# A change to a kernel

A Trainium2 kernel in raw Bass. Each change is traced through the code before it is run; then its result is given, and at the end why.

## The inputs

From the reference program:

~~~python
kernel_name = 'mk_adaln_d2_jaxref_r8_89d2e4'
~~~

The reference program's inputs, by name, type and shape:

~~~text
L0_attn_inputs: float32 [1, 2048, 128]
L0_attn_WQ: float32 [128, 128]
L0_attn_WK: float32 [128, 128]
L0_attn_WV: float32 [128, 128]
L0_ffn_Wr: float32 [128, 16]
L0_ffn_br: float32 [16]
L0_ffn_W1: float32 [16, 128, 512]
L0_ffn_b1: float32 [16, 512]
L0_ffn_W2: float32 [16, 512, 128]
L0_ffn_b2: float32 [16, 128]
L0_c: float32 [1, 128]
L0_wmod: float32 [128, 768]
L1_attn_W_qkvb: float32 [3088, 128]
L1_attn_W_o: float32 [128, 1024]
L1_attn_ln_g: float32 [128]
L1_attn_ln_b: float32 [128]
L1_ffn_gate_w: float32 [128, 16]
L1_ffn_gate_b: float32 [16]
L1_ffn_w1: float32 [16, 128, 176]
L1_ffn_b1: float32 [16, 176]
L1_ffn_w3: float32 [16, 128, 176]
L1_ffn_b3: float32 [16, 176]
L1_ffn_w2: float32 [16, 176, 128]
L1_ffn_b2: float32 [16, 128]
L1_ffn_sw1: float32 [128, 352]
L1_ffn_sb1: float32 [352]
L1_ffn_sw3: float32 [128, 352]
L1_ffn_sb3: float32 [352]
L1_ffn_sw2: float32 [352, 128]
L1_ffn_sb2: float32 [128]
L1_c: float32 [1, 128]
L1_wmod: float32 [128, 768]
~~~

## The kernel

This version passes the check below. Parts that the changes do not touch are left out, as marked.

~~~python
import functools
from contextlib import ExitStack
import concourse.bass as bass
from concourse import mybir
ALU = mybir.AluOpType
ACT = mybir.ActivationFunctionType
AX_X = mybir.AxisListType.X
F32 = mybir.dt.float32
BF16 = mybir.dt.bfloat16
I32 = mybir.dt.int32
U32 = mybir.dt.uint32
P = 128
EPS = 1e-5
def after(eng, sem, n):
    if isinstance(n, int) and n <= 0:
        return
    eng.wait_ge(sem, n)
# ... lines 18 to 58 left out
def build(nc, x, WQ, WK, WV, Wr0, br0, W1, b1, W2, b2, c01, wmod0, wmod1,
# ... lines 60 to 62 left out
    NT = T // P
    E = Wr0.shape[1]
# ... lines 65 to 68 left out
    HS = sw1.shape[1]
    SC = [(a, min(P, HS - a)) for a in range(0, HS, P)]
# ... lines 71 to 88 left out
    with ExitStack() as ctx:
# ... lines 90 to 93 left out
        bank = ctx.enter_context(nc.psum_tensor("bank", [P, 8, 512], F32))
# ... lines 95 to 110 left out
        sw2s = sb("sw2s", [P, len(SC), D])
        sb13 = sb("sb13", [P, 2, len(SC)])
# ... lines 113 to 116 left out
        before = sb("before", [P, P], BF16)
# ... lines 118 to 126 left out
        mcol = sb("mcol", [P, 2, 4])
# ... lines 128 to 174 left out
        sh_silu = [big[:, sh_at + 512 * c:sh_at + 512 * (c + 1)] for c in range(len(SC))]
        sh_gated = [[big[:, sh_at + 512 * c:sh_at + 512 * (c + 1)]
                     for c in range(len(SC) * (1 + d), len(SC) * (2 + d))] for d in range(2)]
        last_rows = SC[-1][1]
# ... lines 179 to 185 left out
        def layer_norm(name, xn=None):
# ... lines 187 to 189 left out
            return {
# ... lines 191 to 196 left out
                "normed": sem(name + "_normed"),
# ... lines 198 to 201 left out
        def ln_moments(dve, n, t, b):
            dve.wait_ge(n["moments"], 2 * t + 1)
            settle(dve, passed)
            dve.bn_aggr(n["mv"][:, b, :], n["stats"][:, b % 2, :]).then_inc(n["moments"], 1)
        def ln_deviation(act, n, t, b):
            act.wait_ge(n["moments"], 2 * t + 2)
            act.activation(n["r"][:, b, 0:1], n["mv"][:, b, 1:2], ACT.Ln, bias=eps[:, :]).then_inc(n["rstd"], 1)
            act.wait_ge(n["rstd"], 2 * t + 1)
            act.activation(n["r"][:, b, 1:2], n["r"][:, b, 0:1], ACT.Exp, scale=-0.5).then_inc(n["rstd"], 1)
        def ln_scale(dve, n, src, t, b):
            dve.wait_ge(n["rstd"], 2 * t + 2)
            dve.tensor_scalar(n["xn"][b], src, n["mv"][:, b, 0:1], n["r"][:, b, 1:2],
                              ALU.subtract, ALU.mult).then_inc(n["normed"], 1)
        PICK, RANK, GATE = 10, 4, 4
        def router(layer, ln, scale_shift, logits_ps, rank_ps, xT_ps):
            n = f"router{layer}_"
            return {
                "layer": layer, "ln": ln, "ss": scale_shift,
                "logits_ps": logits_ps, "rank_ps": rank_ps, "xT_ps": xT_ps,
                "hb": sb(n + "hT", [P, 2, P]),
                "lg": sb(n + "lg", [P, 2, 2, E]),
                "top": sb(n + "top", [P, 2, 2, 8]),
                "ti": sb(n + "ti", [P, 2, 2, 8], U32),
                "tf": sb(n + "tf", [P, 2, 2, 2]),
                "hot": sb(n + "hot", [P, 2, 2, 2, E]),
                "pick": sb(n + "pick", [P, 2, 2, E], BF16),
                "dx": sb(n + "dx", [P, 2, 2 * E + 4]),
                "ex": sb(n + "ex", [P, 2, 2 * E + 4]),
                "se": sb(n + "se", [P, 2, 2, 2]),
                "rk": sb(n + "rk", [P, 2, 2, E]),
                "sel": sb(n + "sel", [P, 2, 2, 2, E]),
                "pf": sb(n + "pf", [P, 2, 4]),
                "at": sb(n + "at", [P, 2, 4], I32),
                "xT": sem(n + "xT"),
                "h": sem(n + "h"),
                "logits": sem(n + "logits"),
                "picked": sem(n + "picked"),
                "exps": sem(n + "exps"),
                "rank": sem(n + "rank"),
                "placed": sem(n + "placed"),
                "gated": sem(n + "gated"),
                "doubled": sem(n + "doubled"),
                "sent": [sem(n + f"sent{h}") for h in range(2)],
            }
        def wait_rows_sent(eng, r, t, b):
            if not (isinstance(t, int) and t < 4):
                eng.wait_ge(r["sent"][b // 2], 16 * (t - b))
        def pe_transpose(pe, r, t, b):
            pe.wait_ge(r["ln"]["normed"], t + 1)
            after(pe, r["h"], t)
            pe.transpose(r["xT_ps"], r["ln"]["xn"][b], ident[:, :]).then_inc(r["xT"], 1)
        def act_modulate(act, r, t, b):
            act.wait_ge(r["xT"], t + 1)
            after(act, r["logits"], t - 1)
            act.activation(r["hb"][:, b % 2, :], r["xT_ps"], ACT.Identity,
                           bias=r["ss"][0], scale=r["ss"][1]).then_inc(r["h"], 1)
        def pe_logits(pe, r, t, b):
            pe.wait_ge(r["h"], t + 1)
            pe.matmul(r["logits_ps"][:, b % 2, :], r["hb"][:, b % 2, :], Wr[:, r["layer"], :],
                      start=True, stop=True).then_inc(r["logits"], 1)
        def pick_parts(dve, r):
            def add_bias(t, h, g, k):
                dve.wait_ge(r["logits"], t + 1)
                dve.tensor_tensor(r["lg"][:, h, :, :], r["logits_ps"],
                                  brB[:, r["layer"], :].unsqueeze(1).to_broadcast([P, 2, E]),
                                  ALU.add).then_inc(r["picked"], 1)
            def largest(t, h, g, k):
                dve.wait_ge(r["picked"], k + 1)
                settle(dve, passed)
                for i in range(2):
                    dve.max(r["top"][:, h, i, :], r["lg"][:, h, i, :]).then_inc(r["picked"], 1)
            def indices(t, h, g, k):
                lg, top, dx = r["lg"][:, h, :, :], r["top"][:, h, :, :], r["dx"][:, h, :]
                dve.wait_ge(r["picked"], k + 3)
                settle(dve, passed)
                for i in range(2):
                    dve.max_index(r["ti"][:, h, i, :], top[:, i, :], lg[:, i, :]).then_inc(r["picked"], 1)
                after(dve, r["exps"], g - 1)
                dve.tensor_tensor(dx[:, 0:2 * E].rearrange("p (i e) -> p i e", i=2), lg,
                                  top[:, :, 0:1].to_broadcast([P, 2, E]), ALU.subtract).then_inc(r["picked"], 1)
                dve.tensor_tensor(dx[:, 2 * E:2 * E + 4].rearrange("p (i k) -> p i k", i=2), top[:, :, 0:2],
                                  top[:, :, 0:1].to_broadcast([P, 2, 2]), ALU.subtract).then_inc(r["picked"], 1)
            def as_float(t, h, g, k):
                dve.wait_ge(r["picked"], k + 5)
                dve.tensor_scalar(r["tf"][:, h, :, :], r["ti"][:, h, :, 0:2], 1.0, None, ALU.mult
                                  ).then_inc(r["picked"], 1)
            def one_hot(t, h, g, k):
                dve.wait_ge(r["picked"], k + 8)
                dve.tensor_tensor(r["hot"][:, h, :, :, :].rearrange("p i k e -> p (i k) e"),
                                  expert_id[:, :].unsqueeze(1).to_broadcast([P, 4, E]),
                                  r["tf"][:, h, :, :].rearrange("p i k -> p (i k)").unsqueeze(2)
                                  .to_broadcast([P, 4, E]), ALU.is_equal).then_inc(r["picked"], 1)
            def both(t, h, g, k):
                dve.wait_ge(r["picked"], k + 9)
                after(dve, r["rank"], g - 1)
                dve.tensor_tensor(r["pick"][:, h, :, :], r["hot"][:, h, :, 0, :], r["hot"][:, h, :, 1, :],
                                  ALU.add).then_inc(r["picked"], 1)
            return [of_group(part, PICK) for part in (add_bias, largest, indices, as_float, one_hot, both)]
# ... lines 300 to 304 left out
        def act_exps(act, r, t, b, q):
            if b % 2 == 0:
                return
            h, g = b // 2, 2 * q + b // 2
            act.wait_ge(r["picked"], PICK * g + 7)
            after(act, r["gated"], GATE * (g - 1))
            act.activation(r["ex"][:, h, :], r["dx"][:, h, :], ACT.Exp).then_inc(r["exps"], 1)
        def pe_rank(pe, r, t, b, q):
# ... lines 313 to 315 left out
            pe.wait_ge(r["picked"], PICK * (g + 1))
# ... lines 317 to 325 left out
        def place_parts(dve, r):
# ... lines 327 to 346 left out
                dve.reciprocal(r["se"][:, h, 1, :], r["se"][:, h, 0, :]).then_inc(r["gated"], 1)
            def stored(t, h, g, k):
                if not (isinstance(t, int) and t < 4):
                    dve.wait_ge(r["sent"][h], 16 * (t - 1 - 2 * h))
                dve.wait_ge(r["placed"], k + 4)
                dve.tensor_scalar(r["at"][:, h, :], r["pf"][:, h, :], 1.0, None, ALU.mult).then_inc(r["gated"], 1)
                dve.wait_ge(r["gated"], GATE * g + 2)
                dve.tensor_tensor(gates[:, r["layer"], bass.ds(t - 1, 2), :],
                                  r["ex"][:, h, 2 * E:2 * E + 4].rearrange("p (i k) -> p i k", i=2),
                                  r["se"][:, h, 1, :].unsqueeze(2).to_broadcast([P, 2, 2]),
                                  ALU.mult).then_inc(r["gated"], 1)
            return [of_group(part, RANK) for part in (by_expert, chosen, summed, stored)]
        def pool_double(pool, r, t, b):
            if r["layer"] == 0:
                wait_rows_sent(pool, r, t, b)
            pool.wait_ge(r["ln"]["normed"], t + 1)
            settle(pool, passed)
            if r["layer"] == 0:
                pool.tensor_copy(rows[:, b, :, 0:D], r["ln"]["xn"][b].unsqueeze(1).to_broadcast([P, TOPK, D])
                                 ).then_inc(r["doubled"], 1)
            else:
                pool.tensor_copy(rows[:, b, 1, 0:D], rows[:, b, 0, 0:D]).then_inc(r["doubled"], 1)
            pool.tensor_copy(rows[:, b, :, D:RW].rearrange("p k a -> p (k a)").bitcast(I32),
                             result_row[:, bass.ds(t, 1), :].rearrange("p a k -> p (a k)")).then_inc(r["doubled"], 1)
        def pool_send(pool, r, t, b, q):
            if b % 2 == 0:
                return
            h, g = b // 2, 2 * q + b // 2
            pool.wait_ge(r["gated"], GATE * g + 3)
            pool.wait_ge(r["doubled"], 2 * t + 2)
            settle(pool, passed)
            for i in range(2):
                for k in range(TOPK):
                    c = 2 * i + k
                    pool.indirect_dma_start(xs[r["layer"]], bass.IndirectOffsetOnAxis(r["at"][:, h, c:c + 1], 0),
                                            rows[:, b - 1 + i, k, :], None).then_inc(r["sent"][h], 16)
        normed = sb("normed_tokens", [P, 4, D])
        own = {2: [normed[:, b, :] for b in range(4)], 5: [rows[:, b, 0, 0:D] for b in range(4)]}
        ln1, ln2, ln3, ln4, ln5 = (layer_norm(f"ln{k}", own.get(k)) for k in range(1, 6))
        stats1 = sb("ln1_all_stats", [P, NT, 6])
        mv1, r1 = sb("ln1_all_mv", [P, NT, 2]), sb("ln1_all_r", [P, 2, NT])
        small = [bank[:, 6, 2 * E * i:2 * E * (i + 1)].rearrange("p (i e) -> p i e", i=2) for i in range(2)]
        router0 = router(0, ln2, (mcol[:, 0, 2:3], mcol[:, 0, 3:4]), *small,
                         bank[:, 5, 0:P])
        router1 = router(1, ln5, (mcol[:, 1, 2:3], mcol[:, 1, 3:4]), *small,
                         bank[:, 6, P:2 * P])
        turned1, beta = bank[:, 7, 0:P], bank[:, 7, P:P + NH]
        attn1 = bank[:, 6, 2 * P:3 * P]
        ends = (0, 7)
        routers = [router0, router1]
        by_row, cumulated = bank[0:E, 7, 0:P], bank[:, 7, P:P + E]
        count_row, value_row = bank[0:1, 7, P + E:P + 2 * E], bank[0:1, 7, 2 * P:4 * P]
        a_mv, a_xT, a_h, a_win = sem("a_moments"), sem("a_xT"), sem("a_h"), sem("a_window")
        a_kv, a_k, a_v = sem("a_kv"), sem("a_k_copied"), sem("a_v_copied")
        a_hs, a_vt, a_vtc = sem("a_hsum"), sem("a_vtot"), sem("a_vtot_copied")
        b_q, b_qT, b_s, b_sm = sem("b_q"), sem("b_qT"), sem("b_scores"), sem("b_masked")
        b_nm, b_p, b_pp, b_pT, b_pTc = sem("b_negmax"), sem("b_exp"), sem("b_probs"), sem("b_pT"), sem("b_pTc")
        b_o, b_ao, b_x = sem("b_out"), sem("b_attended"), sem("b_x")
        t_cnt, t_dve, t_cum, t_val, t_ready = (sem("t_counts"), sem("t_dve"), sem("t_cumulated"),
                                               sem("t_values"), sem("t_ready"))
        t_counted = sem("t_counted")
        z_sent = sem("zero_rows_sent")
        e_x = [sem(f"e_x{b}") for b in range(NB)]
        e_y = [sem(f"e_y{b}") for b in range(NB)]
        e_xT, e_xTc, e_h, e_hb, e_hT, e_hTc, e_o, e_yo = (
            sem("e_xT"), sem("e_xTc"), sem("e_hidden"), sem("e_hb"), sem("e_hT"), sem("e_hTc"),
            sem("e_out"), sem("e_yo"))
        e_silu, e_act = sem("e_silu"), sem("e_act")
        d_x, d_gy = sem("d_x"), sem("d_gated_results")
        d_g = [sem(f"d_results{h}") for h in range(2)]
        w2_scaled, w2_low = sem("w2_scaled"), sem("w2_low_scaled")
        d_xT, d_h, d_q, d_k, d_v, d_b = sem("d_xT"), sem("d_h"), sem("d_q"), sem("d_k"), sem("d_v"), sem("d_beta")
        DS = 9
        d_eb = sem("d_exp_beta")
        d_e, d_f, d_qk, d_sum = sem("d_exp"), sem("d_feature"), sem("d_qk"), sem("d_sums")
        d_vT, d_vTc, d_o, d_y = sem("d_vT"), sem("d_vTc"), sem("d_out"), sem("d_y")
        f_one = sem("f_bias_rows")
        f_in, f_h, f_a, f_g, f_o, f_x = (sem("f_in"), sem("f_hidden"), sem("f_act"), sem("f_gated"), sem("f_out"),
                                        sem("f_x"))
        g_first = sem("g_first_added")
        g_x, g_st = sem("g_x"), sem("g_stored")
        g_g = [sem(f"g_results{h}") for h in range(NT // 2)]
        def zero_rows(eng, engine, l, first, count):
            eng.wait_ge(t_counted, l + 1)
            for a in range(first, first + count, 8):
                n = table(engine, counts, 0, T)(a, 8)
                for i in range(8):
                    eng.dma_start(xs[l][bass.ds(n[i] + (a + i) * REGION, P), :], zeros[:, :]).then_inc(z_sent, 16)
        def table(engine, entries, at, top):
            def look_up(t, count):
                _, values = nc.values_load_multi_w_load_instructions(
                    entries[0:1, bass.ds(t + at, count)], engines=[engine], min_val=0, max_val=top,
# ... lines 439 to 447 left out
        def xt(t):
            return xres[:, bass.ds(t * D, D)]
        block = ctx.enter_context(nc.Block())
        @block.sync
        def _(sp):
# ... lines 453 to 471 left out
            for k, (w, b) in enumerate(((sw1, sb1), (sw3, sb3))):
                sp.dma_start(sw13[:, k, :], w).then_inc(ld_l1, 16)
                for c, (a, m) in enumerate(SC):
                    sp.dma_start(sb13[0:m, k, c:c + 1], b[a:a + m].rearrange("(p a) -> p a", a=1)).then_inc(ld_l1, 16)
            for c, (a, m) in enumerate(SC):
                sp.dma_start(sw2s[0:m, c, :], sw2[a:a + m, :]).then_inc(ld_l1, 16)
            sp.dma_start(sw2s[last_rows:last_rows + 1, len(SC) - 1, :], sb2.rearrange("(a n) -> a n", a=1)).then_inc(ld_l1, 16)
# ... lines 479 to 482 left out
            for l in range(2):
# ... lines 484 to 489 left out
                def load(t, b, q, row):
                    if l or not (isinstance(t, int) and t < NB):
# ... lines 492 to 511 left out
                def results(t, b, q):
                    if b % 2:
                        return
                    if not (isinstance(t, int) and t < 4):
# ... lines 516 to 537 left out
        def _(pool):
# ... lines 539 to 592 left out
            def add_results(t, b, q):
                for k in range(TOPK):
                    pool.wait_ge(d_gy, 2 * t + k + 1)
                    after(pool, d_x, 2 * t + k)
                    pool.tensor_tensor(xt(t), xt(t), yg[b][:, k * D:(k + 1) * D], ALU.add).then_inc(d_x, 1)
# ... lines 598 to 601 left out
            def residual(t, b, q):
                pool.wait_ge(ln4["normed"], t + 1)
                pool.tensor_tensor(ya[b], ln4["xn"][b], lnG[:, 0, :], ALU.mult).then_inc(d_y, 1)
# ... lines 605 to 607 left out
                pool.tensor_tensor(xt(t), xt(t), ya[b], ALU.add).then_inc(d_y, 1)
            run_tiles(pool, NT, 4, [(8, lambda t, b, q: pool_send(pool, router1, t, b, q)),
                                    (6, lambda t, b, q: pool_double(pool, router1, t, b)), (3, product), (4, residual),
# ... lines 611 to 617 left out
        def _(act):
# ... lines 619 to 627 left out
            def hidden(t, b, q):
                act.wait_ge(a_xT, t + 1)
                act.activation(hT[:, bass.ds(t * P + BAND, P)], bank[:, b, 0:P], ACT.Identity,
                               bias=mcol[:, 0, 0:1], scale=mcol[:, 0, 1:2],
# ... lines 632 to 652 left out
            run_tiles(act, NT, 4, [
                (0, queries), (2, probs), (1, exps), (4, lambda t, b, q: act_modulate(act, router0, t, b)),
                (3, lambda t, b, q: ln_deviation(act, ln2, t, b)),
                (5, lambda t, b, q: act_exps(act, router0, t, b, q))])
# ... lines 657 to 663 left out
            def relu(t, b, q):
                act.wait_ge(e_hT, t + 1)
                after(act, e_o, t - 1)
                act.activation(hbT[b % 2], bank[:, 3 + b % 2, :], ACT.Relu).then_inc(e_hTc, 1)
            zero_rows(act, mybir.EngineType.Activation, 0, E // 2, E // 2)
            run_tiles(act, SLOTS, NB, [(0, tokens(0, router0["ss"])), (2, relu)])
            def gate_results(t, b, q):
                act.wait_ge(d_g[b // 2], 16 * (q + 1))
                for k in range(TOPK):
                    y = yg[b][:, k * D:(k + 1) * D]
                    g = gates[:, 0, bass.ds(t, 1), :].rearrange("p a k -> p (a k)")[:, k:k + 1]
                    act.activation(y, y, ACT.Copy, scale=g).then_inc(d_gy, 1)
            def hidden1(t, b, q):
                act.wait_ge(d_xT, t + 1)
                after(act, d_o, t - 3)
                act.activation(h3T[b], turned1, ACT.Identity,
                               bias=mcol[:, 1, 0:1], scale=mcol[:, 1, 1:2]).then_inc(d_h, 1)
            def feature_parts(k, ready, bk):
                def stage(t, b, q):
                    act.wait_ge(ready, t + 1)
                    after(act, d_sum, DS * (t - 2) + 6)
                    act.activation(rf[b % 2][:, k * HD:(k + 1) * HD], bank[:, bk:bk + 2, :].rearrange("p a n -> p (a n)"),
                                   ACT.Relu, scale=-1.0).then_inc(d_e, 1)
                    act.wait_ge(d_e, 4 * t + 2 * k + 1)
                    act.activation(ef[b % 2][:, k * HD:(k + 1) * HD], rf[b % 2][:, k * HD:(k + 1) * HD], ACT.Exp,
                                   scale=-1.0).then_inc(d_e, 1)
                return stage
            def beta_parts(t, b, q):
                act.wait_ge(d_b, t + 1)
                act.activation(eb[:, 0, :], beta, ACT.Relu, scale=-1.0).then_inc(d_eb, 1)
                act.activation(eb[:, 1, :], beta, ACT.Abs).then_inc(d_eb, 1)
                act.wait_ge(d_eb, 3 * t + 2)
                after(act, d_sum, DS * (t - 1) + 5)
                act.activation(eb[:, 2:4, :], eb[:, 0:2, :], ACT.Exp, scale=-1.0).then_inc(d_eb, 1)
            def values_turned(t, b, q):
                after(act, d_o, t)
                for k in range(2):
                    act.wait_ge(d_vT, 2 * t + k + 1)
                    act.copy(vT[:, k * 512:(k + 1) * 512], bank[:, 4 + k, :]).then_inc(d_vTc, 1)
            def keep(t, b, q):
                act.wait_ge(router1["h"], t + 1)
                act.copy(hT[:, bass.ds(t * P, P)], router1["hb"][:, b % 2, :]).then_inc(f_in, 1)
            run_tiles(act, NT, 4, [
                (3, feature_parts(0, d_q, 0)), (3, beta_parts), (3, feature_parts(1, d_k, 2)),
                (7, lambda t, b, q: act_modulate(act, router1, t, b)), (2, hidden1), (4, values_turned),
                (1, lambda t, b, q: ln_deviation(act, ln3, t, b)), (5, lambda t, b, q: ln_deviation(act, ln5, t, b)),
                (4, lambda t, b, q: ln_deviation(act, ln4, t, b)),
                (7, lambda t, b, q: act_exps(act, router1, t, b, q)), (7, keep), (0, gate_results)])
            act.preload_act_table_set("silu_and_others")
            for t in range(T // 512):
                for c, (a, m) in enumerate(SC):
                    act.wait_ge(f_h, 2 * (len(SC) * t + c) + 1)
                    after(act, f_g, len(SC) * (t - 1) + c + 1)
                    act.activation(sh_silu[c][0:m, :], bank[0:m, c, :], ACT.Silu,
                                   bias=sb13[0:m, 0, c:c + 1]).then_inc(f_a, 1)
            def silu(t, b, q):
                act.wait_ge(e_hb, SLOTS + t + 1)
                act.wait_ge(e_hT, SLOTS + t - 1)
                act.activation(act1[b % 2], hb[b % 2][:, 0:H1], ACT.Silu).then_inc(e_silu, 1)
            def act_turned(t, b, q):
                act.wait_ge(e_hT, SLOTS + t + 1)
                act.wait_ge(e_o, SLOTS + t - 1)
                act.copy(hbT[b % 2][0:K1, 0:2 * P], bank[0:K1, 3 + b % 2, 0:2 * P]).then_inc(e_hTc, 1)
            run_tiles(act, SLOTS, NB, [(2, silu), (0, tokens(1, router1["ss"])), (3, act_turned)])
        @block.vector
        def _(dve):
            steps = [0]
            def link(ins):
                steps[0] += 1
                ins.then_inc(s_silu, 1)
                dve.wait_ge(s_silu, steps[0])
            dve.wait_ge(s_silu_act, 1)
            link(dve.tensor_scalar(sc[:, 1, :], sc[:, 0, :], 1.0, None, ALU.add))
            link(dve.reciprocal(sc[:, 2, :], sc[:, 1, :]))
            link(dve.tensor_tensor(sc[:, 3, :], sc[:, 2, :], cT[:, :], ALU.mult))
            dve.tensor_copy(siluB[:, :, :], sc[:, 3, :].unsqueeze(2).to_broadcast([P, 2, P])).then_inc(s_mod_used, 1)
            dve.wait_ge(ld_x, 16)
            settle(dve, passed)
            for t in range(NT):
                dve.bn_stats(stats1[:, t, :], xt(t)).then_inc(ln1["moments"], 1)
            dve.wait_ge(ln1["moments"], NT)
            settle(dve, passed)
            for t in range(NT):
                dve.bn_aggr(mv1[:, t, :], stats1[:, t, :]).then_inc(a_mv, 1)
            dve.wait_ge(s_mod, 1)
            cols = bank[:, 4, 0:8].rearrange("p (l k i) -> p l k i", l=2, k=2)
            mcols = mcol[:, :, :].rearrange("p l (k i) -> p l k i", k=2)
            dve.tensor_scalar(mcols[:, :, :, 0], cols[:, :, :, 0], 1.0, None, ALU.mult).then_inc(s_silu, 1)
            dve.tensor_scalar(mcols[:, :, :, 1], cols[:, :, :, 1], 1.0, None, ALU.add).then_inc(s_silu, 1)
            steps[0] += 2
            g = bank[:, 0:4, 0:D]
# ... lines 755 to 766 left out
            def scale_all(t, b, q):
                dve.wait_ge(ln1["rstd"], 2)
                after(dve, a_xT, t - 1)
                dve.tensor_scalar(ln1["xn"][b], xt(t), mv1[:, bass.ds(t, 1), :].rearrange("p a k -> p (a k)")[:, 0:1],
                                  r1[:, 1, bass.ds(t, 1)], ALU.subtract, ALU.mult).then_inc(ln1["normed"], 1)
# ... lines 772 to 804 left out
            def add_attended(t, b, q):
                dve.wait_ge(b_ao, t + 1)
                dve.scalar_tensor_tensor(xt(t), ao[:, :], st6[:, 5, b:b + 1], xt(t), ALU.mult, ALU.add).then_inc(b_x, 1)
            def measure2(t, b, q):
                dve.wait_ge(b_x, t + 1)
                ln_stats(dve, ln2, xt(t), t, b)
            def norm2(t, b, q):
                after(dve, router0["doubled"], 2 * (t - 4) + 1)
                ln_scale(dve, ln2, xt(t), t, b)
            picks, places = pick_parts(dve, router0), place_parts(dve, router0)
            run_tiles(dve, NT, 4, [
                (2, excess), (1, masked), (3, attended), (6, places[0]), (2, inverse), (6, places[1]), (1, negated),
                (3, add_attended), (4, norm2), (6, places[2]), (3, measure2), (6, places[3]),
                (3, lambda t, b, q: ln_moments(dve, ln2, t, b)), (5, picks[0]), (5, picks[1]), (5, picks[2]),
                (5, picks[3]), (5, picks[4]), (5, picks[5])])
# ... lines 820 to 855 left out
            def result(l):
                def stage(t, b, q, e):
                    dve.wait_ge(e_o, l * SLOTS + t + 1)
                    if l or not (isinstance(t, int) and t < NB):
# ... lines 860 to 869 left out
            dve.wait_ge(ld_l1, 16 * (4 + 2 * (1 + len(SC)) + len(SC) + 1))
            for k in range(2):
                link(dve.tensor_tensor(lnG[:, k, :], lnB[:, k, :], gB[:, 1, 0, :], ALU.mult))
            for c, (a, m) in enumerate(SC):
                m += c == len(SC) - 1
                link(dve.tensor_tensor(sw2s[0:m, c, :], sw2s[0:m, c, :], gB[0:m, 1, 1, :], ALU.mult))
            def measure3(t, b, q):
                dve.wait_ge(d_x, 2 * t + 2)
                ln_stats(dve, ln3, xt(t), t, b)
            def feature(k):
                def stage(t, b, q):
                    dve.wait_ge(d_e, 4 * t + 2 * k + 2)
                    dve.scalar_tensor_tensor(ef[b % 2][:, k * HD:(k + 1) * HD],
                                             bank[:, 2 * k:2 * k + 2, :].rearrange("p a n -> p (a n)"), 0.0,
                                             ef[b % 2][:, k * HD:(k + 1) * HD], ALU.max, ALU.add).then_inc(d_f, 1)
                return stage
            def feature_sums(t, b, q):
                dve.wait_ge(d_f, 2 * t + 2)
                dve.reduce_sum(qk_sums[:, :, :], ef[b % 2].rearrange("p (k h d) -> p k h d", k=2, h=NH), AX_X).then_inc(d_sum, 1)
            def sums_product(t, b, q):
                dve.wait_ge(d_sum, DS * t + 1)
                dve.tensor_tensor(sums[:, 1, :], qk_sums[:, 0, :], qk_sums[:, 1, :], ALU.mult).then_inc(d_sum, 1)
            def sigmoid_product(t, b, q):
                dve.wait_ge(d_eb, 3 * t + 3)
                dve.wait_ge(d_sum, DS * t + 2)
                dve.scalar_tensor_tensor(sums[:, 2, :], eb[:, 3, :], 1.0, sums[:, 1, :], ALU.add, ALU.mult
                                         ).then_inc(d_sum, 1)
            def sigmoid_inverse(t, b, q):
                dve.wait_ge(d_sum, DS * t + 3)
                dve.reciprocal(sums[:, 3, :], sums[:, 2, :]).then_inc(d_sum, 1)
            def sigmoid(t, b, q):
                dve.wait_ge(d_sum, DS * t + 4)
                dve.tensor_tensor(sums[:, 4, :], sums[:, 3, :], eb[:, 2, :], ALU.mult).then_inc(d_sum, 1)
            def qk_reduced(t, b, q):
                dve.wait_ge(d_qk, t + 1)
                dve.reduce_sum(sums[:, 0, :], rf[b % 2][:, 0:HD].rearrange("p (h d) -> p h d", h=NH), AX_X).then_inc(d_sum, 1)
            def coefficient(t, b, q):
                dve.wait_ge(d_sum, DS * t + 6)
                dve.scalar_tensor_tensor(sums[:, 5, :], sums[:, 0, :], float(DH) ** -0.5, sums[:, 4, :],
                                         ALU.mult, ALU.mult).then_inc(d_sum, 1)
            def weighted(t, b, q):
                k0 = DS * t
                dve.wait_ge(d_sum, k0 + 7)
                dve.wait_ge(d_v, t + 1)
                after(dve, d_vT, 2 * t)
                for k in range(2):
                    n = NH // 2
                    dve.tensor_tensor(vc[:, k * 512:(k + 1) * 512].rearrange("p (h d) -> p h d", h=n),
                                      bank[:, 4 + k, :].rearrange("p (h d) -> p h d", h=n),
                                      sums[:, 5, k * n:(k + 1) * n].unsqueeze(2).to_broadcast([P, n, DH]),
                                      ALU.mult).then_inc(d_sum, 1)
            def measure4(t, b, q):
                dve.wait_ge(d_o, t + 1)
                ln_stats(dve, ln4, attn1, t, b)
            def scale4(t, b, q):
                after(dve, d_y, 3 * (t - 2) + 1)
                ln_scale(dve, ln4, attn1, t, b)
            def measure5(t, b, q):
                dve.wait_ge(d_y, 3 * t + 3)
                ln_stats(dve, ln5, xt(t), t, b)
            def norm5(t, b, q):
                wait_rows_sent(dve, router1, t, b)
# ... lines 932 to 944 stand in the diff
                    dve.wait_ge(f_h, 2 * (len(SC) * t + c) + 2)
                    dve.wait_ge(f_a, len(SC) * t + c + 1)
                    dve.scalar_tensor_tensor(sh_gated[t % 2][c][0:m, :], bank[0:m, 3 + c, :], sb13[0:m, 1, c:c + 1],
                                             sh_silu[c][0:m, :], ALU.add, ALU.mult).then_inc(f_g, 1)
            def shared_add(t):
                dve.wait_ge(f_o, t + 1)
                xi = xres[:, t * 512:(t + 1) * 512]
                dve.tensor_tensor(xi, xi, bank[:, 6, :], ALU.add).then_inc(f_x, 1)
            tiles_of_experts(1)
            for d in range(2):
                dve.memset(sh_gated[d][-1][last_rows:last_rows + 1, :], 1.0).then_inc(f_one, 1)
            shared_gate(0)
            places_of_slots(1)
            shared_gate(1)
            slots_as_row(1)
            shared_add(0)
            shared_gate(2)
            shared_add(1)
            shared_gate(3)
            shared_add(2)
            shared_add(3)
            def gated(t, b, q, e):
                dve.wait_ge(e_silu, t + 1)
                dve.tensor_tensor(act1[b % 2], act1[b % 2], hb[b % 2][:, H1:2 * H1], ALU.mult).then_inc(e_act, 1)
            dve.wait_ge(ld_w1, 96 * E)
            link(dve.tensor_tensor(b2B[:, :].rearrange("p (e d) -> p e d", e=E), b2B[:, :].rearrange("p (e d) -> p e d", e=E),
                                   gB[:, 1, 1, :].unsqueeze(1).to_broadcast([P, E, D]), ALU.mult))
            run_slots(dve, SLOTS, NB, [(1, biased(1, 2 * H1)), (4, result(1)), (2, gated)], experts)
            def add_result(t, k):
                y = y_all[:, (2 * t + k) * D:(2 * t + k + 1) * D]
                dve.scalar_tensor_tensor(xt(t), y, gates[:, 1, t, k:k + 1], xt(t),
                                         ALU.mult, ALU.add).then_inc((g_first, g_x)[k], 1)
            for h in range(NT // 2):
                dve.wait_ge(g_g[h], 16)
                for t in (2 * h, 2 * h + 1):
                    add_result(t, 0)
                for t in (2 * h, 2 * h + 1):
                    dve.wait_ge(g_first, t + 1)
                    add_result(t, 1)
        @block.tensor
        def _(pe):
# ... lines 986 to 999 left out
            def turn(t, b, q):
                pe.wait_ge(ln1["normed"], t + 1)
# ... lines 1002 to 1042 left out
            def router_logits0(t, b, q):
                if b % 2 == 0 and not (isinstance(t, int) and t < 2):
                    pe.wait_ge(router0["placed"], RANK * (2 * q + b // 2 - 1) + 1)
                pe_logits(pe, router0, t, b)
# ... lines 1047 to 1066 left out
            cumulate_tiles(0)
            turn_slots(0)
            pe.wait_ge(t_ready, 1)
            experts = table(mybir.EngineType.PE, tbl, P, E - 1)
            def slot_turn(l):
                def stage(t, b, q, e):
                    pe.wait_ge(e_x[b], 16 * (l * (SLOTS // NB) + q + 1))
                    after(pe, e_xTc, l * SLOTS + t - 1)
                    pe.transpose(bank[:, ends[b % 2], 0:P], xg[b][:, 0:D], ident[:, :]).then_inc(e_xT, 1)
                return stage
            def slot_hidden(l, w, width):
                def stage(t, b, q, e):
                    pe.wait_ge(e_xTc, l * SLOTS + t + 1)
                    after(pe, e_hb, l * SLOTS + t - 1)
                    pe.matmul(bank[:, 1 + b % 2, 0:width], xgT[b % 2], w[:, bass.ds(e * width, width)],
                              start=True, stop=True).then_inc(e_h, 1)
                return stage
            def slot_turn_hidden(t, b, q, e):
                pe.wait_ge(e_hb, t + 1)
                after(pe, e_hTc, t - 1)
                for c in range(C0):
                    last = pe.transpose(bank[:, 3 + b % 2, c * P:(c + 1) * P], hb[b % 2][:, c * P:(c + 1) * P], ident[:, :])
                last.then_inc(e_hT, 1)
            def slot_out(t, b, q, e):
                if isinstance(t, int) and t == 0:
                    pe.wait_ge(w2_scaled, E)
                pe.wait_ge(e_hTc, t + 1)
                after(pe, e_yo, t - 1)
                for c in range(C0):
                    last = pe.matmul(bank[:, 5 + b % 2, 0:D], hbT[b % 2][:, c * P:(c + 1) * P],
                                     W2s[:, bass.ds(e * H0 + c * D, D)], start=(c == 0), stop=(c == C0 - 1))
                last.then_inc(e_o, 1)
            def weights_ready():
                pe.wait_ge(ld_w0, 64)
                pe.wait_ge(w2_low, E // 2)
            run_slots(pe, SLOTS, NB, [(1, slot_hidden(0, W1s, H0)), (0, slot_turn(0)), (2, slot_turn_hidden),
                                      (3, slot_out)], experts, weights_ready)
            pe.wait_ge(e_yo, SLOTS)
            pe.wait_ge(ld_l1, 16 * (4 + 2 * (1 + len(SC)) + len(SC) + 1))
            def turn1(t, b, q):
                pe.wait_ge(ln3["normed"], t + 1)
                after(pe, d_h, t)
                after(pe, d_eb, 3 * t)
                pe.transpose(turned1, ln3["xn"][b], ident[:, :]).then_inc(d_xT, 1)
            def project(k, s):
                def stage(t, b, q):
                    pe.wait_ge(d_h, t + 1)
                    after(pe, d_f, 2 * (t - 1) + k + 1) if k < 2 else after(pe, d_vTc, 2 * t)
                    for i in range(2):
                        last = pe.matmul(bank[:, 2 * k + i, :], h3T[b], Wqkvb[:, k * HD + i * 512:k * HD + (i + 1) * 512],
                                         start=True, stop=True)
                    last.then_inc(s, 1)
                return stage
            def project_beta(t, b, q):
                pe.matmul(beta, h3T[b], Wqkvb[:, 3 * HD:3 * HD + NH], start=True, stop=True).then_inc(d_b, 1)
            def turn_values(t, b, q):
                pe.wait_ge(d_sum, DS * (t + 1))
                for k in range(2):
                    for c in range(4):
                        last = pe.transpose(bank[:, 4 + k, c * P:(c + 1) * P], vc[:, (4 * k + c) * P:(4 * k + c + 1) * P],
                                            ident[:, :])
                    last.then_inc(d_vT, 1)
            def attn_out(t, b, q):
                pe.wait_ge(d_vTc, 2 * t + 2)
                if b % 2 == 0 and not (isinstance(t, int) and t < 4):
                    pe.wait_ge(router1["picked"], PICK * (2 * q + b // 2 - 2) + 1)
                pe.matmul(attn1, h3T[b], ident[:, :], start=True, stop=False)
                for c in range(HD // P):
                    last = pe.matmul(attn1, vT[:, c * P:(c + 1) * P], Wo[:, c, :],
                                     start=False, stop=(c == HD // P - 1))
                last.then_inc(d_o, 1)
            def rank1(t, b, q):
                pe.wait_ge(ln4["normed"], min(t + 4, NT) if isinstance(t, int) else t + 4)
                pe_rank(pe, router1, t, b, q)
            def router_turn1(t, b, q):
                pe.wait_ge(ln4["normed"], min(t + 3, NT) if isinstance(t, int) else t + 3)
                if b % 2 == 0 and not (isinstance(t, int) and t < 2):
                    pe.wait_ge(router1["placed"], RANK * (2 * q + b // 2 - 1) + 1)
                pe_transpose(pe, router1, t, b)
            def shared_chunk(t, c):
                a, m = SC[c]
                after(pe, f_g, len(SC) * (t - 1) + c + 1)
                for k in range(2):
                    pe.matmul(bank[0:m, 3 * k + c, :], sw13[:, k, a:a + m], hT[:, t * 512:(t + 1) * 512],
                              start=True, stop=True).then_inc(f_h, 1)
            def first_chunk(c):
                def stage(t, b, q):
                    if isinstance(t, int) and t == NT - 1:
                        pe.wait_ge(f_in, 4)
                        shared_chunk(0, c)
                return stage
            run_tiles(pe, NT, 4, [
                (3, project(0, d_q)), (3, project(1, d_k)), (3, project_beta), (8, rank1), (7, router_turn1),
                (4, turn_values), (2, turn1), (7, lambda t, b, q: pe_logits(pe, router1, t, b)), (4, attn_out),
                (3, project(2, d_v))] + [(5 + c, first_chunk(c)) for c in range(len(SC))])
            def shared_hidden(t):
                pe.wait_ge(f_in, 4 * t + 4)
                for c in range(len(SC)):
                    shared_chunk(t, c)
            def shared_out(t):
                pe.wait_ge(f_g, len(SC) * (t + 1))
                after(pe, f_x, t)
                for i in range(4):
                    o = bank[:, 6, i * D:(i + 1) * D]
                    for c, (a, m) in enumerate(SC):
                        m += c == len(SC) - 1
                        last = pe.matmul(o, sh_gated[t % 2][c][0:m, i * P:(i + 1) * P], sw2s[0:m, c, :],
                                         start=(c == 0), stop=(c == len(SC) - 1))
                last.then_inc(f_o, 1)
            pe.wait_ge(d_eb, 3 * NT)
            count_experts(1)
            shared_hidden(1)
            cumulate_tiles(1)
            pe.wait_ge(f_one, 2)
            shared_out(0)
            shared_hidden(2)
            turn_slots(1)
            shared_out(1)
            shared_hidden(3)
            shared_out(2)
            shared_out(3)
            pe.wait_ge(f_x, T // 512)
            pe.wait_ge(t_ready, 2)
            def slot_turn_act(t, b, q, e):
                pe.wait_ge(e_act, t + 1)
                after(pe, e_hTc, SLOTS + t - 1)
                for c in range(2):
                    last = pe.transpose(bank[0:K1, 3 + b % 2, c * P:(c + 1) * P], act1[b % 2][:, c * K1:(c + 1) * K1],
                                        ident[:, :])
                last.then_inc(e_hT, 1)
            def slot_out1(t, b, q, e):
                pe.wait_ge(e_hTc, SLOTS + t + 1)
                after(pe, e_yo, SLOTS + t - 1)
                for c in range(2):
                    last = pe.matmul(bank[:, 5 + b % 2, 0:D], hbT[b % 2][0:K1, c * P:(c + 1) * P],
                                     w2s[:, bass.ds(e * 2 * D + c * D, D)], start=(c == 0), stop=(c == 1))
                last.then_inc(e_o, 1)
            pe.wait_ge(ld_w1, 96 * E)
            pe.wait_ge(w2_scaled, E + 1)
# ... lines 1206 to 1240 left out
~~~

## The check

Each version is built for the chip and then run in the instruction-level simulator with its race detector on. The run must end, and the outputs must be finite and agree with the reference within bounds. A version can fail by a data race, a semaphore race, a deadlock, NaN or inf, wrong values, a read of memory that it has not written, or a refusal by the build. The simulator fills memory that was never written with NaN and refuses most reads of bytes that still belong to an earlier tile.

## Change 1, to the kernel above

~~~diff
--- before.py
+++ after.py
@@ -932,13 +932,14 @@
                 ln_scale(dve, ln5, xt(t), t, b)
             picks, places = pick_parts(dve, router1), place_parts(dve, router1)
             run_tiles(dve, NT, 4, [
-                (8, places[0]), (6, norm5), (8, places[1]), (1, measure3), (8, places[2]), (5, measure5),
-                (8, places[3]), (1, lambda t, b, q: ln_moments(dve, ln3, t, b)),
-                (5, lambda t, b, q: ln_moments(dve, ln5, t, b)), (3, feature(0)), (7, picks[0]), (3, feature(1)),
-                (7, picks[1]), (3, feature_sums), (7, picks[2]), (3, sums_product), (4, measure4),
-                (3, sigmoid_product), (7, picks[3]), (4, lambda t, b, q: ln_moments(dve, ln4, t, b)),
-                (3, sigmoid_inverse), (1, lambda t, b, q: ln_scale(dve, ln3, xt(t), t, b)), (3, sigmoid),
-                (7, picks[4]), (3, qk_reduced), (7, picks[5]), (3, coefficient), (4, scale4), (3, weighted)])
+                (6, norm5), (1, measure3), (3, feature(0)), (1, lambda t, b, q: ln_moments(dve, ln3, t, b)),
+                (8, places[0]), (3, feature(1)), (8, places[1]), (3, feature_sums), (8, places[2]),
+                (5, measure5), (8, places[3]), (3, sums_product), (7, picks[0]),
+                (5, lambda t, b, q: ln_moments(dve, ln5, t, b)), (3, sigmoid_product), (7, picks[1]),
+                (1, lambda t, b, q: ln_scale(dve, ln3, xt(t), t, b)), (3, sigmoid_inverse), (7, picks[2]),
+                (4, measure4), (3, sigmoid), (7, picks[3]), (3, qk_reduced),
+                (4, lambda t, b, q: ln_moments(dve, ln4, t, b)), (3, coefficient), (7, picks[4]), (3, weighted),
+                (4, scale4), (7, picks[5])])
             def shared_gate(t):
                 after(dve, f_o, t - 1)
                 for c, (a, m) in enumerate(SC):
~~~

### Trace

**Step 1. The hunk.** There is one hunk, the stage list of `run_tiles(dve, NT, 4, [...])` for layer 1. It adds and drops no stage and changes no lag. It alters issue order on the vector queue within a pipeline step. The stages touch:
- PSUM banks 0 to 3 (`feature`), 4 and 5 (`weighted`), and 6 (`places[0]`, `picks[0]`, `measure4`, `scale4`).
- Semaphores, among them `d_f`, `d_sum`, `picked`, `placed`, `gated`, and the moments and normed semaphores of ln3, ln4 and ln5.

The body of `run_tiles` is left out. From its calls, step s runs the list in order with tile t = s - lag.

**Step 2. Do counted chains keep their order?** `d_sum` takes DS = 9 increments per tile: `feature_sums`, `sums_product`, `sigmoid_product`, `sigmoid_inverse`, `sigmoid`, `qk_reduced`, `coefficient`, then two from `weighted`. The new list has these in that order. For tile 0, `coefficient` waits for 6 and `weighted` for 7; for tile 1, 15 and 16. `picks[0..5]` and `places[0..3]` are in order, and so are `feature(0)` and `feature(1)`. For ln3, ln4 and ln5, stats precede moments, and the scaling follows moments (ln5's one step later, lag 6 after 5). Every numeric wait still names the increment it named before.

**Step 3. Can the earlier features deadlock with `places`?** In step s, `feature(0)` of tile s-3 waits for `d_e`, which needs `d_q`. PE issues `project(0)`, `project(1)` and `project_beta` before `rank1` and `router_turn1`. `router_turn1` at even tiles waits for `placed`, which `places[0]` gives, and `places[0]` now follows `feature(0)`. The feature needs only the projections, which do not sit behind `router_turn1`. `feature(1)` needs ACT's `beta_parts` (`d_b` and an earlier `d_sum`) and `d_k`. There is no cycle.

**Step 4. Pool.** `pool_send` of tile s-8 waits for `gated`, from `places[3]`. Before `places[3]`, DVE now waits for `d_e`, `d_f`, `d_x` and `d_y`. `measure5` of tile s-5 needs `residual` of the preceding step. `measure3` preceded `places[3]` already, and its need has not moved past that point. `qk_reduced` needs Pool's `product`, which stands behind `pool_send` and `pool_double`; both `places[3]` and `norm5` precede `qk_reduced`. This closes.

**Step 5. ACT and the late stages.** `ln_scale` of ln3 needs `ln_deviation` of ln3, behind `act_modulate`, `hidden1` and `values_turned` on ACT. Those need `router_turn1`, `turn1` and `turn_values`, none of which waits for a later DVE stage of the same step. `attn_out` waits at even tiles for `picks[0]` of the same step, and `picks[0]` precedes `measure4`. `weighted` now precedes `scale4`; its `d_v` comes from `project(2)` behind `attn_out`, which does not need `scale4` of that step. No cycle is found.

**Step 6. Who protects `attn1`?** `attn1 = bank[:, 6, 2 * P:3 * P]` is one buffer. PE writes it in `attn_out`; DVE reads it in `measure4` and in `scale4` (`ln_scale(dve, ln4, attn1, t, b)`). Before `attn_out(t)` overwrites it, `scale4(t-1)` must be complete.

In a middle step, s = 10, `attn_out(6)` follows `router_turn1(3)`, which waits for ln4 `normed` >= 6. Six completions cover tiles 0 to 5, so `scale4(5)` is complete. That case is ordered.

`router_turn1` has lag 7, so it does not run in steps 4, 5 and 6. What orders `attn_out(1)` in step 5 after `scale4(0)` in step 4?

**Step 7. The waits for `attn_out(1)`.** Its own wait is `d_vTc` >= 4. Tile 1 is odd, so there is no `picked` wait. ACT's `values_turned(1)` waits for `d_o` >= 1, which is only `attn_out(0)`, and for `d_vT` >= 3 and 4. PE's `turn_values(1)` waits for `d_sum` >= 18, the last increment of `weighted(1)`, issued by DVE in step 4.

Old order of step 4: `coefficient(1)`, `scale4(0)`, `weighted(1)`. The Vector queue is strict FIFO, and the Trainium skill's PSUM page makes an engine-attached increment a sign of completion. Thus 18 on `d_sum` covered the earlier `scale4(0)`.

New order: `coefficient(1)`, `weighted(1)`, `scale4(0)`. Now 18 is reached before `scale4(0)` starts, and that chain no longer covers it.

**Step 8. Is there another path?** The remaining work before `attn_out(1)` is examined:
- PE step 5: `project(0)` and `project(1)` of tile 2 wait for `d_f` 3 and 4, from step 4 before `weighted`. `turn1(3)` waits for ln3 `normed` >= 4, from `ln_scale` in step 4, which also precedes `scale4(0)`. It also waits for `d_h` and for `d_eb` >= 9.
- ACT: `beta_parts(2)` waits for `d_sum` 14; `feature_parts` for `d_sum` 6; `hidden1(3)` for `d_xT`. Step 4's `ln_deviation` of ln4 is an input of `scale4(0)`, not a consequence.
- ACT's `gate_results(4)` waits for a load whose guard lines are left out. Reusing the slots of tiles 0 and 1 calls only for their `add_results`, long before Pool's `residual(0)`, the stage that depends on `scale4(0)`.
- DVE's step 5 work follows `scale4(0)`, but none of it is waited for by these PE or ACT instructions.

No printed path orders `scale4(0)`'s read of bank 6 before `attn_out(1)`'s write of the same bytes. Step 6 repeats it with `attn_out(2)` and `scale4(1)`, where the `picked` wait is waived by `t < 4`. The same-bank pair is also what the PSUM page calls a collision if simultaneous.

**Step 9. Other bank 6 readers.** `places[0]` is covered by the `placed` wait in `router_turn1`, and `picks[0]` by the `picked` wait in `attn_out`. At the tail, `rank1` waits for all picks of its group. `norm5` now leads the step, yet its `wait_rows_sent` names sends of an earlier step, and its `rstd` comes from the preceding step. These hold.

**Step 10. Weighing.** No deadlock or changed count appears. The fault is the lost order between `scale4(t-1)` and `attn_out(t)` for tiles 1 and 2 in the prologue. In time, eight transposes and the ACT copies may let `scale4` finish first, so values may well be right. The race detector goes by ordering, however, and it is expected to report a PSUM read on DVE against a PE write of `attn1`. The forecast is a data race. The main doubt is a hidden order through the left-out loader lines.

Verdict before the run: it fails with a data race (chance of passing: 8 in 100).

### Result

The version failed with a data race.

~~~text
PsumBankConflict: PSUM bank conflict (core 0): PE WRITE(bank) and the earlier DVE READ(bank) both use PSUM bank 6, partitions 0-31, and nothing orders them: the earlier instruction is DVE instruction #559 and engine PE is only synchronized with DVE instructions through #558.
Prior Instruction I-5204 : DVE TensorScalarPtr wait:S[ln4_rstd]>=2 out=[dt.float32@ln4_xn_set:[[256, 128], [1, 128]]] in=[dt.float32@bank_set+3328:[[4096, 128], [1, 128]], dt.float32@ln4_mv_set:[[8, 128], [1, 1]], dt.float32@ln4_r_set+1:[[8, 128], [1, 1]]] op0=AluOpType.subtract reverse0=False op1=AluOpType.mult reverse1=False apply_transpose=False is_tensor_scalar_addr=False is_scalar_tensor_tensor=False is_tensor_tensor_scan=False negate_second_output=False  update:S[ln4_normed]++1
Current Instruction I-8785 :  PE Matmult wait:S[d_vTc]>=4 out=[dt.float32@bank_set+3328:[[4096, 128], [1, 128]]] in=[dt.float32@ident_set:[[128, 128], [1, 128]], dt.float32@work_set+6272:[[7168, 128], [1, 128]]] start_tensor_calc=True stop_tensor_calc=False tile_size=(128, 128) tile_position=(0, 0) 
~~~

## Trying a fix

Steps 6 to 8 found this: DVE #559 is `scale4(0)`, reading bank 6 at 3328; PE's write is `attn_out(1)`, with `d_vTc` >= 4, synchronized only through #558. The repair must make `attn_out(t)` wait for `scale4(t-1)`, whatever the place of `weighted`; ln4 `normed` >= t also covers `attn_out(2)`.

~~~diff
--- before.py
+++ after.py
@@ -1130,4 +1130,5 @@
             def attn_out(t, b, q):
                 pe.wait_ge(d_vTc, 2 * t + 2)
+                after(pe, ln4["normed"], t)
                 if b % 2 == 0 and not (isinstance(t, int) and t < 4):
                     pe.wait_ge(router1["picked"], PICK * (2 * q + b // 2 - 2) + 1)
~~~

`scale4` adds one to ln4 `normed` per tile, so count t covers tiles 0 to t-1 and closes both prologue cases. `scale4(t-1)` belongs to the previous step and needs only `attn_out(t-1)` and earlier work, so no cycle arises. From `attn_out(3)` on, `router_turn1` already waits for at least this count. No increment or buffer changes. The remaining risk is a second conflict, hidden by the first or resting on lines left out. Chance of passing: 90 in 100.

The patched version passed the check.

The pass confirms that `after(pe, ln4["normed"], t)` closes the reported pair, with no second fault or deadlock; the patched version was not run on a chip. The patch cures the fault and keeps the new order. It gives up only `attn_out(1)` and `attn_out(2)` running ahead of `scale4`. By the reasoning of step 7, moving `(4, scale4)` before `(3, weighted)` should also mend it; that was not run. "needs only `attn_out(t-1)` and earlier work" is false: `weighted(t)`, ahead in the queue, needs `project(2)` of tile t, which PE issues after `attn_out(t-1)`. PE still issues it before `attn_out(t)`, so there is no cycle.

## Why change 1 failed

A count raised by a compute instruction of an engine with an in-order queue, such as DVE, covers that engine's compute instructions up to the increment, and nothing behind it. The code and the message give this rule. The PSUM page adds that the order is owed per bank × quadrant. Before the change `scale4` stood ahead of `weighted`, so the last increment of `weighted` carried it along.

On a chip harm is unclear. The hardware does not arbitrate, but eight transposes and two ACT copies stand between `weighted(1)` and the write, and ACT's queue order has made `rstd` ready by then, so overlap looks unlikely. Not run.

The trace in hindsight. The forecast was right, by the reported pair. Step 7 decided it, and step 8 closed the other printed paths; both hold.

The result settles step 8's doubt: no order came through the left-out loader lines for `gate_results`. Step 1 inferred the body of `run_tiles`; the tiles in the message fit that inference. Step 4's account of `product` and step 9's of `places[0]` rested on left-out lines. The repeat with `attn_out(2)` and `scale4(1)` follows from the code but was not reported, and the patched version orders it too.

The first run stopped at the race and left the deadlock steps open. The patched version keeps the new stage list and ran to the end, which bears out steps 3 to 5.

To carry over. When the stages of a software-pipelined engine are reordered, list each read or write of shared memory (in PSUM, of a shared bank × quadrant) whose only cover is a later instruction's increment on the same queue, and check the prologue steps, where waits from deeper stages have not yet begun.
